# A change to a kernel

A Trainium2 kernel in raw Bass. Each change is traced through the code before it is run; then its result is given, and at the end why.

## The inputs

The reference program's inputs, by name, type and shape:

~~~text
x: float32 [3125, 256]
src: int32 [100000]
dst: int32 [100000]
edge_attr_32: float32 [100000, 32]
edge_type_3: int32 [100000]
L0_gnn_W_layer: float32 [256, 256]
L0_gnn_b_layer: float32 [256]
L0_gnn_w_a1: float32 [1, 256]
L0_gnn_b_a1: float32 [1]
L0_gnn_w_a2: float32 [1, 256]
L0_gnn_b_a2: float32 [1]
L0_ffn_attention_mask: float32 [8, 1, 1, 256]
L0_ffn_wr: float32 [256, 1]
L0_ffn_br: float32 [1]
L0_ffn_w1: float32 [256, 1024]
L0_ffn_b1: float32 [1024]
L0_ffn_w2: float32 [1024, 256]
L0_ffn_b2: float32 [256]
L1_gnn_weights: float32 [3, 3, 256, 256]
L1_gnn_roots: float32 [3, 256, 256]
L1_gnn_biases: float32 [3, 256]
L1_gnn_edge_w: float32 [32, 256]
L1_gnn_edge_b: float32 [256]
L1_ffn_Wr: float32 [256, 8]
L1_ffn_br: float32 [8]
L1_ffn_W1: float32 [8, 256, 512]
L1_ffn_b1: float32 [8, 512]
L1_ffn_W2: float32 [8, 512, 256]
L1_ffn_b2: float32 [8, 256]
L1_ffn_gamma: float32 [256]
L1_ffn_beta: float32 [256]
~~~

## The kernel

This version passes the check below. Parts that the changes do not touch are left out, as marked.

~~~python
import math
from contextlib import ExitStack
import concourse.bass as bass
from concourse import mybir
FP32 = mybir.dt.float32
BF16 = mybir.dt.bfloat16
FP16 = mybir.dt.float16
INT32 = mybir.dt.int32
ALU = mybir.AluOpType
ACT = mybir.ActivationFunctionType
X_AXIS = mybir.AxisListType.X
ds = bass.ds
P = 128
# ... lines 14 to 19 left out
EP, EC = 125, 800
R = 3
# ... lines 22 to 27 left out
BKT_A, BKT_B = NT, R * NT
def slots_tiles(buckets):
    return -(-((E + buckets * (P - 1)) // P) // 8) * 8
TA, TB = slots_tiles(BKT_A), slots_tiles(BKT_B)
QB = TB // 4
TURN = 8
XG = 4
AHEAD = 4
# ... lines 36 to 39 left out
RANKED_BESIDE = RANKED_FIRST + PAIRS // 4
# ... lines 41 to 50 left out
def build(nc, t, out):
    ctx = ExitStack()
    with ctx:
# ... lines 54 to 56 left out
        def S(name):
            if name not in sems:
                sems[name] = ctx.enter_context(nc.semaphore(name))
            return sems[name]
# ... lines 61 to 79 left out
            def did(self, ins):
                ins.then_inc(S(self.name), 1)
                self.n += 1
            def settle(self):
                self.eng.wait_ge(S(self.name), self.n)
            def run(self, ins):
                self.did(ins)
                self.settle()
# ... lines 88 to 103 left out
        acc_mem = sb("acc_mem", [P, (BKT_B + 1) * AC])
# ... lines 105 to 118 left out
        iota = sb("iota", [P, P])
        iota_col = sb("iota_col", [P, 1])
        iota_b = sb("iota_b", [P, P], BF16)
        ident = sb("ident", [P, P])
# ... lines 123 to 135 left out
        base_sb = acc_mem[:, o:o + 8 * BKT_B]; o += 8 * BKT_B
        base_r = acc_mem[:, o:o + 8 * BKT_B]; o += 8 * BKT_B
        base_p = [acc_mem[:, o + k * 4 * BKT_B:o + (k + 1) * 4 * BKT_B].bitcast(BF16) for k in range(3)]; o += 12 * BKT_B
# ... lines 139 to 142 left out
        winbc = acc_mem[:, o:o + TB]; o += TB
        fill = acc_mem[:, o:o + 8 * RW]; o += 8 * RW
        kring = acc_mem[:, o:o + 4 * 192].bitcast(BF16).rearrange("p (k c) -> p k c", k=4); o += 4 * 192
        prod = [acc_mem[:EP, o + k * 384:o + (k + 1) * 384] for k in range(2)]; o += 2 * 384
        slotg = acc_mem[:EP, o:o + 40]; o += 40
        pick = acc_mem[:EP, o:o + 80].bitcast(BF16); o += 80
        slotf = acc_mem[:EP, 0:EC]
        lone = acc_mem[:EP, 0:AHEAD * 256].bitcast(FP16).rearrange("p (h k s) -> p h k s", h=AHEAD, k=4)
        lput = acc_mem[:EP, AHEAD * 256:AHEAD * 768].bitcast(FP16).rearrange("p (h k v s) -> p h k v s", h=AHEAD, k=4, v=2)
        acc_end = (BKT_B + 1) * AC
        EREC = acc_end - 80 * RW - 2 * 640
        assert o <= EREC, o
        erec = acc_mem[:, EREC:EREC + 80 * RW].rearrange("p (h c w) -> p h c w", h=4, c=20)
        attr_in = acc_mem[:EP, EREC + 80 * RW:acc_end].rearrange("p (h c f) -> p h c f", h=2, f=F_ATTR)
        late_mem = [sort_mem[:, 7 * EC // 2 + k * 20 * RW:7 * EC // 2 + (k + 1) * 20 * RW] for k in range(4)]
        late_mem += [z(1650, 20 * RW), sb("late_rec", [P, 20 * RW])]
        late_recs = [m_.rearrange("p (c w) -> p c w", w=RW) for m_ in late_mem]
        held = xnt_mem[:, 0:BKT_A * EC // 2].bitcast(BF16)
        kringL = z(2460, 768, BF16).rearrange("p (k c) -> p k c", k=4)
        prodL = [z(3228 + k * 384, 384)[:EP] for k in range(2)]
        slotgL = z(3996, 20)[:EP]
        slot_i, row_i = (z(4016 + k * 20, 20, INT32)[:EP] for k in range(2))
# ... lines 165 to 170 stand in the diff
        padv = xn_mem[:, 2 * TA + TA // 2 + 4:3 * TA + TA // 2 + 4]
        assert AHEAD * 768 + 4 * TA <= 8 * EC
        tone = [m_.bitcast(FP16).rearrange("p (k t) -> p k t", k=4) for m_ in
                [xn_mem[:EP, h * 2 * TA:(h + 1) * 2 * TA] for h in range(2)] +
                [acc_mem[:EP, AHEAD * 768 + h * 2 * TA:AHEAD * 768 + (h + 1) * 2 * TA] for h in range(2)]]
        o = 4 * TA
        o += TA
        tx = xn_mem[:, o:o + TA]; o += TA
        winA = xn_mem[0:1, o:o + TA].bitcast(INT32); o += TA
        assert o <= NT * D
        htab = xt_mem[:, 0:NT * HC].rearrange("p (t c) -> p t c", c=HC)
        wl = z(32, 2 * D).rearrange("p (k d) -> p k d", k=2)
        xtr = z(544, 2 * D).rearrange("p (h c) -> p h c", h=2)
        dots = z(1056, 5 * D).rearrange("p (t d) -> p t d", d=D)
        tbl = z(32, 2 * TA).rearrange("p (t c) -> p t c", c=2)
        fm = z(4060, 160).rearrange("p (h n) -> p h n", h=2)
        o = 0
        seg1 = xt_mem[:, o:o + 3 * 512].bitcast(BF16).rearrange("p (h k s) -> p h k s", h=3, k=8); o += 3 * 512
        vsel = xt_mem[:, o:o + 1024].rearrange("p (k s) -> p k s", k=8); o += 1024
        segw = xt_mem[:, o:o + 1024].rearrange("p (k s) -> p k s", k=8); o += 1024
        onet = xt_mem[:, o:o + 2 * 1024].rearrange("p (h k s) -> p h k s", h=2, k=8); o += 2 * 1024
        assert o <= NT * HC
# ... lines 193 to 226 left out
        at = x_mem[:, 0:TURN * P].rearrange("p (h n) -> p h n", h=TURN)
# ... lines 228 to 234 left out
        same, weighed, before_ = (winbc[:BKT_B, k * 80:k * 80 + BKT_B] for k in range(3))
        attc = z(768, 256).rearrange("p (h n) -> p h n", h=2)
# ... lines 237 to 254 left out
        at_d = dram("at_d", [P, QB * P])
        x2_d = dram("x2_d", [NP_, D])
        baseB_d, baseA_d = dram("baseB_d", [3, EC * BKT_B], BF16), dram("baseA_d", [3, EC * BKT_A], BF16)
        SORT_B = dict(nb=BKT_B, T=TB, cols=5, bodies=EC // 20, key=keyB, base_d=baseB_d, n=0)
        SORT_A = dict(nb=BKT_A, T=TA, cols=10, bodies=EC // 40, key=keyA, base_d=baseA_d, n=1)
        GROUPS_B, GROUPS_A = EC // 5, EC // 10
        BODIES = EC // 20
# ... lines 262 to 264 left out
        def hot_late(g):
            return kringL[:, g % 4, :5 * BKT_B]
        def late_bank(g):
            return bank[4 + g % 2 if g < 4 * RANKED_BESIDE else 7][:EP, :5 * BKT_B]
# ... lines 269 to 271 left out
        def late_step(g):
            return 3 + 3 * (g - 4 * RANKED_BESIDE)
# ... lines 274 to 277 left out
        def _(sp):
# ... lines 279 to 285 left out
            for k, name in enumerate(("L0_gnn_b_layer", "L0_gnn_w_a1", "L0_gnn_w_a2")):
                sp.dma_start(vecs[:, k, :], t[name].rearrange("(a d) -> a d", a=1).broadcast_to([P, D]))\
                    .then_inc(S("att_w_loaded"), 16)
            for k, name in enumerate(("L0_gnn_b_a1", "L0_gnn_b_a2")):
                sp.dma_start(small[:, 320 + k:321 + k], t[name].rearrange("(a d) -> a d", a=1).broadcast_to([P, 1]))\
# ... lines 291 to 293 left out
            for q in range(0, TB // 8, 27):
                n = min(27, TB // 8 - q)
                sp.dma_start(rows8[:, q:q + n, :], fill.rearrange("p (a c) -> p a c", a=1).broadcast_to([P, n, 8 * RW]))\
# ... lines 297 to 303 left out
            def load_rows(i):
                for h in range(2):
                    if i:
                        sp.wait_ge(S("rankedB"), 4 * i + 2 * h - 2)
                    rows = baseB_d[:, (2 * i + h) * 10 * BKT_B:(2 * i + h + 1) * 10 * BKT_B].rearrange("s (k c) -> s k c", k=2)
                    sp.dma_start(kringL[EP:, 2 * h:2 * h + 2, :5 * BKT_B], rows).then_inc(S(f"row{h}"), 16)
# ... lines 310 to 322 left out
            sp.dma_start(be_f, t["L1_gnn_edge_b"].rearrange("(a d) -> a d", a=1).broadcast_to([P, D]))\
# ... lines 324 to 329 left out
            def feed(l, Q):
                h = Q % TURN
                if Q >= TURN:
# ... lines 333 to 336 left out
                    sp.wait_ge(S("seg_ready"), l * QB + Q - TURN + 1)
                elif l:
                    sp.wait_ge(S("attr_packed"), QB)
                    for x_ in range(XG):
                        sp.wait_ge(S(f"landed{x_}"), landed_before(l, x_))
                    sp.wait_ge(S("seg_ready"), l * QB)
                sp.dma_start(rec[h].rearrange("p k w -> p (k w)"),
                             recs[:, Q * 4 * RW:(Q + 1) * 4 * RW]).then_inc(S(f"fed{h}"), 16)
            def store_at(Q):
                sp.wait_ge(S("attr_ready"), Q + 1)
                sp.dma_start(at_d[:, Q * P:(Q + 1) * P], at[:, Q % TURN, :]).then_inc(S(f"at_moved{Q % TURN}"), 16)
            def load_at(l, Q):
# ... lines 349 to 351 left out
                sp.wait_ge(S("projected"), l * QB + max(0, Q - TURN + 1))
                sp.dma_start(at[:, h, :], at_d[:, Q * P:(Q + 1) * P]).then_inc(S(f"at_moved{h}"), 16)
# ... lines 354 to 394 left out
            sp.dma_start(vecs[:, 0:LAYERS, :], t["L1_gnn_biases"].rearrange("(a l) d -> a l d", a=1).broadcast_to([P, LAYERS, D]))\
                .then_inc(S("layer_w_loaded"), 16)
            for l in range(LAYERS):
                lag = LAG if l == 0 else 0
                for Q in range(TURN, QB + lag):
                    if Q < QB:
# ... lines 401 to 405 left out
                    for i in range(NT):
                        if Q == min(READY[i] + TURN - 2, QB - 1):
# ... lines 408 to 410 left out
                if l < LAYERS - 1:
# ... lines 412 to 414 left out
                    for i in range(NT):
                        if READY[i] + TURN + 8 >= QB + lag:
# ... lines 417 to 420 left out
            for k, name in ((2, "L1_ffn_gamma"), (3, "L1_ffn_beta")):
                sp.dma_start(vecs[:, k, :], t[name].rearrange("(a d) -> a d", a=1).broadcast_to([P, D]))\
                    .then_inc(S("norm_w_loaded"), 16)
            sp.wait_ge(S("chosen"), 1)
            for c in range(2):
# ... lines 426 to 432 left out
                sp.dma_start(vecs[:, c, :], t["L1_ffn_b2"][ds(e, 1), :].broadcast_to([P, D])).then_inc(S("moe_w_loaded"), 16)
# ... lines 434 to 445 left out
        def _(pool):
# ... lines 447 to 450 left out
            for late in late_recs:
                g.memset(late, 0.0).then_inc(S("p_const"), 1)
            g.iota(addrB, pattern=[[1, EC]], base=P * TB - EP * EC, channel_multiplier=EC).then_inc(S("p_const"), 1)
            g.iota(iota, pattern=[[1, P]], base=0, channel_multiplier=0,
                   allow_small_or_imprecise_dtypes=True).then_inc(S("p_const"), 1)
            g.iota(iota_b, pattern=[[1, P]], base=0, channel_multiplier=0,
                   allow_small_or_imprecise_dtypes=True).then_inc(S("p_const"), 1)
            g.iota(iota_col, pattern=[[1, 1]], base=0, channel_multiplier=1,
                   allow_small_or_imprecise_dtypes=True).then_inc(S("p_const"), 1)
            g.iota(iotaT, pattern=[[1, TB]], base=0, channel_multiplier=0,
# ... lines 461 to 469 left out
            g.iota(fill.bitcast(INT32).rearrange("p (t c) -> p t c", c=RW)[:, :, W_SRC:W_SRC + 1], pattern=[[1, 8], [0, 1]],
# ... lines 471 to 498 left out
            for l in range(LAYERS):
# ... lines 500 to 508 left out
                def gather_x(i, quads=TURN):
                    for h in range(quads):
                        Q = TURN * i + h
                        pool.wait_ge(S(f"fed{h}"), fed_before(l, h) + i * 16 + 16)
                        if due(2 * Q - 2 * XG + 2):
                            pool.wait_ge(S("multiplied"), l * 2 * QB + 2 * Q - 2 * XG + 2)
# ... lines 515 to 523 left out
        def _(act):
# ... lines 525 to 536 left out
            def make_records(i):
# ... lines 538 to 541 left out
                a.activation(rec_[:, :, 0:F_ATTR], attr_in[:, i % 2, :, :], ACT.Copy).then_inc(S("attr_hi"), 1)
                a.activation(rec_[:, :, W_SRC].bitcast(INT32), itemB[:, 0, i * 20:(i + 1) * 20].bitcast(INT32), ACT.Copy)\
                    .then_inc(S("attr_hi"), 1)
                a.activation(rec_[:, :, W_SEG], itemB[:, 1, i * 20:(i + 1) * 20], ACT.Copy).then_inc(S("attr_hi"), 1)
# ... lines 546 to 558 left out
            def put_values(Q, h):
# ... lines 560 to 562 left out
                for k in range(4):
                    c = slice(4 * Q + k, 4 * Q + k + 1)
                    a.activation(lput[:, h, k, 0, :], lone[:, h, k, :], ACT.Copy, scale=dstm[:, c]).then_inc(S("values_put"), 1)
                    a.activation(lput[:, h, k, 1, :], lone[:, h, k, :], ACT.Copy, scale=segp[:, c]).then_inc(S("values_put"), 1)
# ... lines 567 to 571 left out
            def select(o):
                for k in range(8):
# ... lines 574 to 578 left out
                    a.activation(vsel[:, k, :], seg1[:, o % 3, k, :], ACT.Copy, scale=pay[:, o % 4, k, HC - 1:HC])\
                        .then_inc(S("v_ready"), 1)
            def weigh(o):
                act.wait_ge(S("weight_ready"), o + 1)
                for k in range(8):
                    if o:
                        act.wait_ge(S("att_summed"), 8 * (o - 1) + k + 1)
                    a.activation(segw[:, k, :], seg1[:, o % 3, k, :], ACT.Copy, scale=fm[:, o % 2, 64 + k:65 + k])\
                        .then_inc(S("weighted"), 1)
            def keep_turned(o):
# ... lines 589 to 591 left out
                a.activation(onet[:, o % 2, :, :].rearrange("p k s -> p (k s)"), turned_ps, ACT.Copy).then_inc(S("onet_ready"), 1)
# ... lines 593 to 608 left out
            def turn_all(n, lo=0, hi=NT):
                for tt in range(lo, hi):
                    act.wait_ge(S("xn_all"), n * NT + tt + 1)
                    a.activation(xt[:, :, tt * P:(tt + 1) * P], bank[tt % 2][:, :D].rearrange("p (k n) -> p k n", k=2), ACT.Copy)\
# ... lines 613 to 631 left out
            act.dma_start(vecs[:, 0, :], t["wr_mod"].rearrange("(a d) -> a d", a=1).broadcast_to([P, D]))\
                .then_inc(S("mod_v_loaded"), 16)
            act.dma_start(vecs[:, 1, :], t["L0_ffn_b2"].rearrange("(a d) -> a d", a=1).broadcast_to([P, D]))\
                .then_inc(S("mod_v_loaded"), 16)
            act.dma_start(br_sb, t["L0_ffn_br"].rearrange("(a d) -> a d", a=1).broadcast_to([P, 1]))\
                .then_inc(S("mod_v_loaded"), 16)
            sqrt_of_var(2)
            turn_all(0)
            act.wait_ge(S("mod_w_loaded"), 48)
            hidden(0, ACT.Gelu_apprx_tanh)
            sqrt_of_var(3)
            def clear_windows(w, n):
                a.activation(acc_mem[:, w * AC:(w + n) * AC], zero.broadcast_to([P, n * AC]), ACT.Copy)\
                    .then_inc(S("acc_cleared"), 1)
            act.wait_ge(S("x2_ready"), 1)
            for u in range(4):
                act.wait_ge(S(f"edges_put{u}"), BODIES // 4 * 320)
            for i in range(NT):
                clear_windows(R * i, R)
            clear_windows(BKT_B, 1)
            act.wait_ge(S("x2_moved"), 80)
            act.wait_ge(S("state_ready"), 5)
            for l in range(LAYERS):
                def copy_attr(Q, h, n):
                    act.wait_ge(S("rec_turned"), Q + 1)
                    if due(Q - TURN + 1):
# ... lines 658 to 664 stand in the diff
                        act.wait_ge(S("rec_turned"), Q - 1)
                    a.activation(attc[:, h % 2, :].rearrange("p (k f) -> p k f", k=4), rec[h][:, :, 0:F_ATTR], ACT.Copy)\
                        .then_inc(S("attr_packed"), 1)
                def relu(Q, h):
                    for j in range(2):
                        act.wait_ge(S("multiplied"), l * 2 * QB + 2 * Q + j + 1)
                        mm = msg[:, h % 2, 2 * j:2 * j + 2, :D]
                        a.activation(mm, mm, ACT.Relu).then_inc(S("msg_ready"), 1)
                def flatten(i):
                    n = l * NT + i
                    act.wait_ge(S("flushed_b"), l * TB + min(TB, 4 * READY[i]))
                    if l == 0:
                        act.wait_ge(S("inv_ready"), i + 1)
                    if n:
                        act.wait_ge(S("flat_turned"), 2 * n)
                    for r in range(R):
                        last = a.activation(flat[:, r, :], acc[:, R * i + r, :D], ACT.Copy,
                                            scale=inv[:, R * i + r:R * i + r + 1])
                    last.then_inc(S("flat_ready"), 1)
                def keep_flat_turned(i, b):
                    n = l * NT + i
                    act.wait_ge(S("flat_turned"), 2 * n + b + 1)
                    if n:
                        act.wait_ge(S("applied"), n)
                    a.activation(turned[:, b * 512:(b + 1) * 512], bank[7], ACT.Copy).then_inc(S("turn_copied"), 1)
# ... lines 690 to 694 left out
                for Q in range(QB + 6):
                    if Q < QB:
                        relu(Q, Q % TURN)
                    if l == 0 and Q + 4 < QB:
                        copy_attr(Q + 4, (Q + 4) % TURN, (Q + 4) // TURN)
                    if l == 0 and Q + 5 < QB:
# ... lines 701 to 725 left out
        def _(pe):
            m = nc.tensor
            pe.wait_ge(S("const_ready"), 1)
            def count(s):
# ... lines 730 to 743 left out
                for half in range(2):
                    pe.wait_ge(S("rows_copied"), n_ * 2 + half + 1)
                    G = s["bodies"] * 2
                    for c in range(cols):
                        last = m.transpose(bank[2 + half][:nb, c * G:(c + 1) * G], prod[half][:G, c * nb:(c + 1) * nb],
                                           ident[:G, :G])
# ... lines 750 to 761 left out
                for k in range(8):
                    last = m.transpose(bank[3][:100, k * nb:(k + 1) * nb] if k * nb + nb <= 512 else
                                       bank[4][:100, (k * nb - 450):(k * nb - 450) + nb],
                                       cum[:nb, k * 100:(k + 1) * 100], ident[:nb, :nb])
# ... lines 766 to 775 left out
            def rank_late(g):
# ... lines 777 to 782 left out
                m.matmul(late_bank(g), tri_b[:, :EP], hot_late(g), start=True, stop=True).then_inc(S("rankedB"), 1)
# ... lines 784 to 806 left out
            def turn_xn(tt):
                if due(tt - 1):
                    pe.wait_ge(S("xn_turn_copied"), tt - 1)
                for k in range(2):
                    last = m.transpose(bank[4 + 3 * (tt % 2)][:, k * P:(k + 1) * P], xn[:, tt, k * P:(k + 1) * P], ident)
# ... lines 812 to 826 left out
            m.transpose(bank[7][0:1, 0:P], gmin[:, 0:1], ident).then_inc(S("head_pe"), 1)
# ... lines 828 to 830 left out
            m.transpose(bank[7][:BKT_A, 0:P], a1, ident).then_inc(S("head_pe"), 1)
# ... lines 832 to 851 left out
            def turn_v(o, j):
# ... lines 853 to 855 left out
                for k in range(4):
                    last = m.transpose(bank[j][:, k * P:(k + 1) * P], vsel[:, 4 * j + k, :], ident)
                last.then_inc(S("v_turned"), 1)
            def turn_onehot(o):
# ... lines 860 to 862 left out
                for k in range(8):
                    last = m.transpose(turned_ps[:, k * P:(k + 1) * P], seg1[:, o % 3, k, :], ident_b)
# ... lines 865 to 881 left out
            for s_ in range(OCTS + 3):
# ... lines 883 to 900 left out
                for g in range(4 * RANKED_BESIDE, 4 * BODIES):
                    if s_ == late_step(g):
                        rank_late(g)
            def turn_all(n, ready, rows):
                for tt in range(NT):
# ... lines 906 to 908 left out
                    for k in range(2):
                        last = m.transpose(bank[tt % 2][:, k * P:(k + 1) * P], rows[:, tt, k * P:(k + 1) * P], ident)
# ... lines 911 to 936 left out
                            pe.wait_ge(S("tok_added"), n * NT + c * 4 + q - 3)
                        for j in range(8):
                            last = m.matmul(bank[4 + q][:, :D], hid_sb[:, h, j, q * P:(q + 1) * P], w2_sb[:, j, :],
                                            start=(j == 0), stop=(j == 7))
                        last.then_inc(S("tok_done"), 1)
                pe.wait_ge(S("xt_copied"), n * NT + NT)
                up(0, 512)
                up(1, 512)
                down(0, 0, 512)
                with pe.Fori(1, 3) as i:
                    up(2 * i, 512)
                    down(2 * i - 1, 1, 512)
                    up(2 * i + 1, 512)
                    down(2 * i, 0, 512)
                up(6, NP_ - 6 * 512)
                down(5, 1, 512)
                down(6, 0, NP_ - 6 * 512)
            turn_all(0, "xn2_ready", xn)
            pe.wait_ge(S("mod_w_loaded"), 48)
            two_products(0, choose=count_reached)
            for l in range(LAYERS):
                if l == 0:
# ... lines 959 to 968 stand in the diff
                        pe.wait_ge(S("attr_ready"), Q + 1)
                    else:
                        pe.wait_ge(S(f"at_moved{h}"), kept_before(l, h) + Q // TURN * 16 + 16)
                    if l or Q:
                        pe.wait_ge(S("multiplied"), l * 2 * QB + 2 * Q)
                    for k in range(4):
                        rows = slice(32 * k, 32 * k + 32)
                        m.matmul(proj[:, k, :D], one16[rows, :], wb[rows, :], start=True, stop=False)
                    for k in range(4):
                        rows = slice(32 * k, 32 * k + 32)
                        last = m.matmul(proj[:, k, :D], at[rows, h, :], we[rows, :], start=False, stop=True)
                    last.then_inc(S("projected"), 1)
                def sums(Q):
                    pe.wait_ge(S("seg_ready"), l * QB + Q + 1)
                    for k in range(4):
                        tile = 4 * Q + k
                        if k % 2 == 0:
                            pe.wait_ge(S("msg_ready"), l * 2 * QB + 2 * Q + k // 2 + 1)
                        if l or tile >= 2:
                            pe.wait_ge(S("flushed_b"), l * TB + max(0, tile - 1))
                        m.matmul(bank[5 + tile % 2][:, :AC], oneh[:, Q % 2, k, :], msg[:, Q % 2, k, :], start=True, stop=True)\
                            .then_inc(S("summed"), 1)
# ... lines 991 to 993 left out
                def turn_window(i, b):
# ... lines 995 to 1003 left out
                    for r in (2 * b, 2 * b + 1):
                        rows = flat[:, r, :] if r < R else xw[:, i % 2, :]
                        for c in range(2):
                            last = m.transpose(bank[7][:, (2 * (r % 2) + c) * P:(2 * (r % 2) + c + 1) * P], rows[:, c * P:(c + 1) * P], ident)
# ... lines 1008 to 1017 left out
                for Q in range(QB + 7):
                    if Q + 1 < QB:
                        project(Q + 1)
                    if Q < QB:
                        sums(Q)
                    if l == 0 and Q + 4 < QB:
# ... lines 1024 to 1028 left out
                            turn_window(i, 1)
                        if Q == step_of(i, 6):
                            apply(i)
            for tt in range(NT):
                pe.wait_ge(S("xn4_ready"), tt // 5 + 1)
                for k in range(2):
                    last = m.matmul(bank[4 + k][:, 0:1], x_sb[:, tt, k * P:(k + 1) * P], ones[:, 0:1],
                                    start=(tt == 0), stop=(tt == NT - 1))
            last.then_inc(S("rows_summed"), 1)
            pe.wait_ge(S("gate_w_loaded"), 32)
            pe.wait_ge(S("mean_ready"), 1)
            for k in range(2):
                last = m.matmul(bank[6][0:1, 0:NE], small[:, 490 + k:491 + k], wr_sb[:, k, :], start=(k == 0), stop=(k == 1))
            last.then_inc(S("logits_made"), 1)
            turn_all(1, "xn4_ready", x_sb)
            pe.wait_ge(S("top_ready"), 1)
            m.matmul(bank[5][:, 0:2], ones[0:1, :], gate[0:1, 56:58], start=True, stop=True).then_inc(S("top_spread"), 1)
            pe.wait_ge(S("moe_w_loaded"), 128)
            pe.wait_ge(S("moe_w_scaled"), 1)
            two_products(1)
        @block.vector
        def _(dve):
# ... lines 1051 to 1056 stand in the diff
            st.did(v.tensor_copy(iota_h, iotaT[:, :TA]))
            v.tensor_scalar(tri_b[:EP, :], iota[:EP, :], iota_col[:EP], None, ALU.is_gt).then_inc(S("const_ready"), 1)
            dve.wait_ge(S("ids_loaded"), 48)
            v.tensor_single_scalar(hi_i, src_i, 7, ALU.logical_shift_right).then_inc(S("dve_step"), 1); st.n += 1
            v.tensor_single_scalar(lo_i, src_i, 127, ALU.bitwise_and).then_inc(S("dve_step"), 1); st.n += 1
            st.did(v.tensor_copy(itemB[:, 0, :].bitcast(INT32), src_i))
            st.did(v.tensor_scalar(dstm, dst_i, float(-MID), None, ALU.add))
            st.settle()
            st.did(v.tensor_copy(keyA, hi_i))
            st.did(v.tensor_scalar(segp, lo_i, 1.0, None, ALU.add))
            st.settle()
            st.did(v.tensor_single_scalar(hi_i, dst_i, 7, ALU.logical_shift_right))
            st.did(v.tensor_single_scalar(lo_i, dst_i, 127, ALU.bitwise_and))
            st.settle()
            st.did(v.scalar_tensor_tensor(keyB, hi_i, float(R), rel_i, ALU.mult, ALU.add))
            st.did(v.tensor_copy(itemB[:, 1, :], lo_i))
            st.settle()
            dve.sem_inc(S("items_ready"), 1)
            def count(s):
                nb, cols, n_, T = s["nb"], s["cols"], s["n"], s["T"]
                before = n_ * GROUPS_B
                def onehot(k, q):
                    kr = hot(s, k, q)[:EP].rearrange("p (c b) -> p c b", b=nb)
                    io = iota_b[:EP, 0:nb].rearrange("p (a b) -> p a b", a=1).broadcast_to([EP, cols, nb])
                    ky = s["key"][:, ds(q * cols, cols)].rearrange("p (c a) -> p c a", a=1).broadcast_to([EP, cols, nb])
                    return v.tensor_tensor(kr, io, ky, ALU.is_equal)
# ... lines 1083 to 1091 left out
                if n_ == 0:
# ... lines 1093 to 1098 left out
                    st.run(v.tensor_scalar(same, iota[:nb, :nb], col(12), None, ALU.is_ge))
                    st.run(v.scalar_tensor_tensor(same, iota[:nb, :nb], col(13), same, ALU.is_lt, ALU.mult))
# ... lines 1101 to 1116 left out
                if n_ == 0:
# ... lines 1118 to 1121 left out
                    st.run(v.scalar_tensor_tensor(before_, bank[5][:nb, 64:64 + nb], float(P), iota[:nb, :nb], ALU.mult, ALU.add))
# ... lines 1123 to 1148 left out
                if n_ == 0:
                    st.run(v.tensor_copy(col(15), bank[2][:nb, 2:3]))
                    st.run(v.tensor_scalar(small[:nb, 16:16 + NT], iota[:nb, :NT], float(R), col(15), ALU.mult, ALU.is_equal))
# ... lines 1152 to 1165 left out
                        st.run(v.tensor_scalar(ordp.rearrange("a (i k) -> a i k", k=4)[:, :, k], bank[7][0:1, 0:NT], step, first,
                                               ALU.mult, ALU.add))
            def rank_A(i):
                for k in range(4):
                    q = i * 4 + k
                    dve.wait_ge(S("ranked"), q + 1)
                    v.tensor_tensor(prod[k % 2][:, :10 * BKT_A], bank[k % 2][:EP, :10 * BKT_A],
                                    hot(SORT_A, k, q)[:EP], ALU.mult).then_inc(S("rank_masked"), 1)
                    dve.wait_ge(S("rank_masked"), q + 1)
                    v.tensor_reduce(slotg[:, k * 10:(k + 1) * 10],
                                    prod[k % 2][:, :10 * BKT_A].rearrange("p (c b) -> p c b", b=BKT_A),
                                    X_AXIS, ALU.add).then_inc(S("rank_summed"), 1)
                dve.wait_ge(S("rank_summed"), i * 4 + 4)
                v.tensor_scalar(slotf[:, ds(i * 40, 40)], slotg[:, :40], 0.0, None, ALU.add).then_inc(S("slots_kept"), 1)
                dve.wait_ge(S("slots_kept"), i + 1)
            def split_slots():
                st.run(v.tensor_copy(hi_i, slotf))
                st.run(v.tensor_single_scalar(lo_i, hi_i, 127, ALU.bitwise_and))
                st.run(v.tensor_single_scalar(hi_i, hi_i, 7, ALU.logical_shift_right))
                st.did(v.tensor_copy(loA, lo_i))
                st.run(v.tensor_copy(tileA, hi_i))
            def late_onehot(g):
# ... lines 1188 to 1194 stand in the diff
            def late_product(g):
                dve.wait_ge(S("rankedB"), g + 1)
                if g >= 2:
                    dve.wait_ge(S("dve_step"), slots_step[g - 2])
                v.tensor_tensor(prodL[g % 2][:, :5 * BKT_B], late_bank(g), hot_late(g)[:EP], ALU.mult).then_inc(S("maskedB"), 1)
            def late_slots(g):
                dve.wait_ge(S("maskedB"), g + 1)
                st.did(v.tensor_reduce(slotgL[:, g % 4 * 5:g % 4 * 5 + 5],
                                       prodL[g % 2][:, :5 * BKT_B].rearrange("p (c b) -> p c b", b=BKT_B), X_AXIS, ALU.add))
                slots_step[g] = st.n
            def late_address(i):
                st.settle()
                st.run(v.tensor_copy(slot_i, slotgL))
                st.did(v.tensor_single_scalar(row_i, slot_i, 127, ALU.bitwise_and))
                st.run(v.tensor_single_scalar(slot_i, slot_i, 7, ALU.logical_shift_right))
                v.scalar_tensor_tensor(addrB[:EP, i * 20:(i + 1) * 20], row_i, float(TB), slot_i, ALU.mult, ALU.add)\
                    .then_inc(S("addr_ready"), 1)
            def late_group(g):
                late_product(g)
                late_slots(g)
                if g % 4 == 3:
                    late_address(g // 4)
# ... lines 1217 to 1276 left out
            for c, dst in ((1, a1), (2, a2)):
                for t0 in range(0, NT, 5):
                    vb = vecs[:, c:c + 1, :].broadcast_to([P, 5, D])
                    st.run(v.tensor_tensor(dots, htab[:, t0:t0 + 5, :D], vb, ALU.mult))
                    st.run(v.tensor_reduce(dst[:, t0:t0 + 5], dots, X_AXIS, ALU.add))
            st.did(v.tensor_scalar(a1, a1, small[:, 320:321], None, ALU.add))
            st.run(v.tensor_scalar(a2, a2, small[:, 321:322], None, ALU.add))
            st.run(v.tensor_reduce(gmin[:, 0:1], a2, X_AXIS, ALU.min, negate=True))
            dve.sem_inc(S("head_step"), 1)
            dve.wait_ge(S("head_pe"), 1)
            st.run(v.tensor_reduce(gmin[0:1, 1:2], bank[7][0:1, 0:P], X_AXIS, ALU.max))
            dve.sem_inc(S("head_step"), 1)
            dve.wait_ge(S("head_pe"), 2)
            st.run(v.tensor_copy(gmin[:, 1:2], bank[7][:, 256:257]))
            st.did(v.tensor_scalar(a1, a1, gmin[:, 1:2], None, ALU.subtract))
            st.run(v.tensor_scalar(htab[:, :, D + 1], a2, gmin[:, 1:2], None, ALU.add))
            dve.sem_inc(S("htab_ready"), 1)
            dve.wait_ge(S("head_pe"), 3)
            st.run(v.tensor_copy(a1t[:BKT_A, :], bank[7][:BKT_A, 0:P]))
            dve.sem_inc(S("head_step"), 1)
            dve.wait_ge(S("head_pe"), 4)
            st.did(v.tensor_scalar(winA, winbc[0:1, :TA], float(AC), None, ALU.mult))
            st.did(v.memset(tx[:, 0:1], 0.0))
            st.did(v.tensor_tensor(tx[:, 1:], winbc[:, 1:TA], winbc[:, :TA - 1], ALU.is_equal))
            st.run(v.tensor_scalar(fm[:, 0, 0:1], iota_col, 12.0, None, ALU.mult))
            late_body(7)
# ... lines 1303 to 1309 stand in the diff
                    v.tensor_scalar(tone[h][:, k, :], iota_h[:EP], tileA[:, 4 * Q + k:4 * Q + k + 1], None, ALU.is_equal)\
                        .then_inc(S("tiles_hot"), 1)
            for p in range(PAIRS):
                g = 4 * RANKED_FIRST + p
                late_onehot(g)
                hot_columns(2 * p, 2 * p % AHEAD)
                if p >= 2:
                    late_product(g - 2)
                hot_columns(2 * p + 1, (2 * p + 1) % AHEAD)
                if p >= 2:
                    late_slots(g - 2)
                    if (g - 2) % 4 == 3:
                        late_address((g - 2) // 4)
            for g in range(4 * RANKED_FIRST + PAIRS - 2, 4 * RANKED_FIRST + PAIRS):
                late_group(g)
            dve.wait_ge(S("column_put"), EC)
            dve.wait_ge(S("h_stored"), 16)
            halves = [(512 * b, min(512, TA - 512 * b)) for b in range(2)]
            for b, (lo_, n) in enumerate(halves):
                st.did(v.tensor_scalar(recS[:, lo_:lo_ + n], bank[2 + b][:, :n], -1.0, None, ALU.add))
            st.settle()
            st.run(v.tensor_scalar(padv, recS, -1.0, fm[:, 0, 0:1], ALU.is_equal, ALU.mult))
            for b, (lo_, n) in enumerate(halves):
                v.scalar_tensor_tensor(recI[:, lo_:lo_ + n], bank[b][:, :n], float(MID), padv[:, lo_:lo_ + n],
                                       ALU.add, ALU.add).then_inc(S("recI_ready"), 1)
            for b, (lo_, n) in enumerate(halves):
                st.did(v.tensor_copy(tbl[:, lo_:lo_ + n, 0], bank[6 + b][:, :n]))
            st.did(v.memset(acc_mem[:, :(BKT_A + 1) * AC], 0.0))
            st.settle()
# ... lines 1339 to 1345 stand in the diff
                dve.wait_ge(S("v_turned"), 2 * o + j + 1)
                v.tensor_reduce(fm[:, o % 2, 4 * j:4 * j + 4], bank[j].rearrange("p (k e) -> p k e", k=4), X_AXIS, ALU.max)\
                    .then_inc(S("v_maxed"), 1)
            def running_max(o):
                h, t8 = o % 2, slice(8 * o, 8 * o + 8)
                run_at = fm[:, h, 16:24]
                vm, run = (fm[:, h, c:c + 8] for c in (0, 8))
                new = tbl[:, t8, 1]
                dve.wait_ge(S("v_maxed"), 2 * o + 2)
                st.run(v.tensor_tensor_scan(run, tx[:, t8], vm, 0.0 if o == 0 else fm[:, 1 - h, 15:16], ALU.mult, ALU.max))
                st.run(v.tensor_tensor(run_at, run, tbl[:, t8, 0], ALU.add))
                v.scalar_tensor_tensor(new, run_at, 0.01, run_at, ALU.mult, ALU.max).then_inc(S("tbl_ready"), 1)
            def rescale(o):
                h = o % 2
                gap = fm[:, h, 56:64]
                dve.wait_ge(S("tbl_ready"), o + 1)
                if o:
                    st.run(v.tensor_tensor(gap, tbl[:, 8 * o - 1:8 * o + 7, 1], tbl[:, 8 * o:8 * o + 8, 1], ALU.subtract))
                else:
                    st.did(v.memset(gap[:, 0:1], 0.0))
                    st.run(v.tensor_tensor(gap[:, 1:], tbl[:, 0:7, 1], tbl[:, 1:8, 1], ALU.subtract))
                st.did(v.tensor_tensor(gap, gap, tx[:, 8 * o:8 * o + 8], ALU.mult))
# ... lines 1368 to 1390 left out
            for s_ in range(OCTS + 3):
                turns_, sums_ = 0 <= s_ - 1 < OCTS, 0 <= s_ - 2 < OCTS
                late = [g for g in range(4 * RANKED_BESIDE, 4 * BODIES) if s_ in (late_step(g), late_step(g) + 1)]
                if s_ >= 3:
                    wins = offsets_A(2 * (s_ - 3) + 1)
                    flush_A(s_ - 3, 4, wins)
                    flush_A(s_ - 3, 5, wins)
                if turns_:
                    maxima(s_ - 1, 0)
                if s_ >= 3:
                    flush_A(s_ - 3, 6, wins)
                if turns_:
                    maxima(s_ - 1, 1)
                if s_ >= 3:
                    flush_A(s_ - 3, 7, wins)
                if turns_:
                    running_max(s_ - 1)
                if sums_:
                    wins = offsets_A(2 * (s_ - 2))
                    flush_A(s_ - 2, 0, wins)
                if turns_:
                    rescale(s_ - 1)
                if sums_:
                    flush_A(s_ - 2, 1, wins)
                if s_ < OCTS:
                    one_hots(s_)
                if turns_:
                    logit_sum(s_ - 1)
                if sums_:
                    flush_A(s_ - 2, 2, wins)
                if turns_:
                    logit_leak(s_ - 1)
                    logit_less(s_ - 1)
                for g in late:
                    if s_ == late_step(g):
                        late_onehot(g)
                    else:
                        late_group(g)
                if sums_:
                    flush_A(s_ - 2, 3, wins)
            def offsets(Q):
                return nc.values_load_multi_w_load_instructions(
                    winB[0:1, 4 * Q:4 * Q + 4], [mybir.EngineType.DVE], min_val=0, max_val=BKT_B * AC,
                    skip_runtime_bounds_check_because="the windows are clamped to the spare one as they are packed")[1]
            def flush(Q, k, wins, bank_, summed, flushed, off):
                if due(Q * 4 + k):
                    dve.wait_ge(flushed, off + Q * 4 + k)
                if k % 2 == 0:
                    dve.wait_ge(summed, off + Q * 4 + k + 2)
                a_ = acc_mem[:, ds(wins[k], AC)]
# ... lines 1441 to 1458 left out
            for t0 in range(0, NT, 5):
                st.run(v.tensor_tensor(tok_dots, xn[:, t0:t0 + 5, :], vecs[:, 0:1, :].broadcast_to([P, 5, D]), ALU.mult))
# ... lines 1461 to 1479 left out
            def largest_reached(key, first):
                st.run(v.memset(prefix, 0.0))
                for n, unit in enumerate((4096.0, 256.0, 16.0, 1.0)):
                    st.run(v.tensor_scalar(bounds, iota[:, 1:16], unit, prefix, ALU.mult, ALU.add))
                    st.run(v.tensor_tensor(at_least, key.rearrange("p (a t) -> p a t", a=1).broadcast_to([P, 15, NT]),
                                           bounds.rearrange("p (d a) -> p d a", a=1).broadcast_to([P, 15, NT]), ALU.is_ge))
# ... lines 1486 to 1517 left out
            st.run(v.tensor_tensor(be_p[1], be_r, be_p[0], ALU.subtract))
            row = small[:, 0:1].bitcast(INT32)
            st.run(v.tensor_copy(row, iota_col))
            st.run(v.tensor_single_scalar(row, row, 31, ALU.bitwise_and))
            st.run(v.tensor_copy(small[:, 1:2], row))
            for c in range(3):
                st.run(v.tensor_scalar(small[:, 2 + c:3 + c], small[:, 1:2], float(c), None, ALU.is_equal))
            st.run(v.tensor_scalar(wb, wb, small[:, 2:3], None, ALU.mult))
            for c in range(2):
                st.run(v.scalar_tensor_tensor(wb, be_p[c], small[:, 3 + c:4 + c], wb, ALU.mult, ALU.add))
            st.run(v.memset(zero, 0.0))
            dve.sem_inc(S("edge_w_ready"), 1)
            for tt in range(NT):
                cf = coef[:, tt:tt + 1]
                y = token_tile(0, tt)
                st.run(v.scalar_tensor_tensor(y, y, cf, xn[:, tt, :], ALU.mult, ALU.add))
                st.run(v.tensor_tensor(x_sb[:, tt, :], x_sb[:, tt, :], y, ALU.add))
                if tt % 5 == 4:
                    dve.sem_inc(S("x2_group"), 1)
                norm_stats(x_sb, tt)
            st.settle()
            dve.sem_inc(S("x2_ready"), 1)
            layer_norm(3, xn, "state_ready", stats_made=True, group=5, order=NORM_ORDER)
# ... lines 1541 to 1557 stand in the diff
                    v.tensor_tensor(oneh[:, Q % 2, :, :], column_numbers.rearrange("p (a s) -> p a s", a=1).broadcast_to([P, 4, P]),
                                    rec[h][:, :, W_SEG:W_SEG + 1].broadcast_to([P, 4, P]), ALU.is_equal)\
                        .then_inc(S("seg_ready"), 1)
                def multiply(Q, j):
                    h = Q % XG
                    if j == 0:
                        dve.wait_ge(S(f"landed{h}"), landed_before(l, h) + Q // XG * 64 + 64)
                        if Q > 1:
                            dve.wait_ge(S("summed"), l * TB + 4 * Q - 4)
                        dve.wait_ge(S("projected"), l * QB + Q + 1)
                    v.tensor_tensor(msg[:, Q % 2, 2 * j:2 * j + 2, :D], proj[:, 2 * j:2 * j + 2, :D],
                                    xg[h][:, 2 * j:2 * j + 2, :], ALU.mult).then_inc(S("multiplied"), 1)
                def keep_counts(i):
                    dve.wait_ge(S("flushed_b"), l * TB + min(TB, 4 * READY[i]))
                    three = inv[:, R * i:R * i + R]
                    st.run(v.tensor_scalar(three, acc[:, R * i:R * i + R, D], 1.0, None, ALU.max))
                    st.run(v.reciprocal(three, three))
                    dve.sem_inc(S("inv_ready"), 1)
                def update(i):
                    n, h = l * NT + i, i % 2
                    dve.wait_ge(S("applied"), n + 1)
                    if n:
# ... lines 1580 to 1599 left out
                for Q in range(QB + 9):
                    if Q < QB:
                        multiply(Q, 0)
                        multiply(Q, 1)
                    if 0 < Q <= QB:
# ... lines 1605 to 1607 left out
                    if Q < QB:
                        compare(Q)
                    if 0 < Q <= QB:
# ... lines 1611 to 1630 left out
            row8 = iota[0:1, 0:8]
# ... lines 1632 to 1680 left out
            def scaled(t0):
                xx = x_sb[:, t0:t0 + 5, :]
                st.run(v.tensor_tensor(xx, xx, vecs[:, 2:3, :].broadcast_to([P, 5, D]), ALU.mult))
# ... lines 1684 to 1710 left out
~~~

## The check

Each version is built for the chip and then run in the instruction-level simulator with its race detector on. The run must end, and the outputs must be finite and agree with the reference within bounds. A version can fail by a data race, a semaphore race, a deadlock, NaN or inf, wrong values, a read of memory that it has not written, or a refusal by the build. The simulator fills memory that was never written with NaN and refuses most reads of bytes that still belong to an earlier tile.

## Change 1, to the kernel above

~~~diff
--- before.py
+++ after.py
@@ -165,6 +165,7 @@
         banks = ctx.enter_context(nc.psum_tensor("banks", [P, 8 * 512], FP32))[:]
         bank = [banks[:, 512 * k:512 * (k + 1)] for k in range(8)]
         turned_ps = bank[2].bitcast(BF16)
+        numbers, column_numbers = (bank[k][:, 3 * P:4 * P] for k in (7, 4))
         proj = banks[:, 0:2048].rearrange("p (k n) -> p k n", k=4)
         recI = xn_mem[:, 0:TA].bitcast(INT32)
         recS = xn_mem[:, TA:TA + TA // 2].bitcast(BF16)
@@ -658,7 +659,7 @@
                         act.wait_ge(S("projected"), Q - TURN + 1)
                     if due(n * 16):
                         act.wait_ge(S(f"at_moved{h}"), n * 16)
-                    a.activation(at[:, h, :], bank[4][:, h % 4 * P:(h % 4 + 1) * P], ACT.Copy).then_inc(S("attr_ready"), 1)
+                    a.activation(at[:, h, :], bank[4][:, Q % 3 * P:(Q % 3 + 1) * P], ACT.Copy).then_inc(S("attr_ready"), 1)
                 def pack_attr(Q, h, n):
                     act.wait_ge(S(f"fed{h}"), fed_before(l, h) + n * 16 + 16)
                     if due(Q - 1):
@@ -959,10 +960,10 @@
                     pe.wait_ge(S("edge_w_ready"), 1)
                     pe.wait_ge(S("tok_added"), NT)
                 def turn(Q):
-                    if Q >= 4:
-                        pe.wait_ge(S("attr_ready"), Q - 3)
+                    if Q >= 3:
+                        pe.wait_ge(S("attr_ready"), Q - 2)
                     pe.wait_ge(S("attr_packed"), Q + 1)
-                    m.transpose(bank[4][:, Q % 4 * P:(Q % 4 + 1) * P], attc[:, Q % 2, :], ident).then_inc(S("rec_turned"), 1)
+                    m.transpose(bank[4][:, Q % 3 * P:(Q % 3 + 1) * P], attc[:, Q % 2, :], ident).then_inc(S("rec_turned"), 1)
                 def project(Q):
                     h = Q % TURN
                     if l == 0:
@@ -1051,6 +1052,7 @@
             v = nc.vector
             st = Steps(dve, "dve_step")
             dve.wait_ge(S("p_const"), 14 + len(late_recs))
+            st.did(v.tensor_copy(numbers, iota))
             st.did(v.tensor_scalar(ident, iota, iota_col, None, ALU.is_equal))
             st.did(v.tensor_scalar(ident_b, iota, iota_col, None, ALU.is_equal))
             st.did(v.tensor_scalar(tri, iota, iota_col, None, ALU.is_gt))
@@ -1188,7 +1190,7 @@
                 if g >= 4:
                     dve.wait_ge(S("maskedB"), g - 3)
                 kr = hot_late(g)[:EP].rearrange("p (c b) -> p c b", b=BKT_B)
-                io = iota_b[:EP, 0:BKT_B].rearrange("p (a b) -> p a b", a=1).broadcast_to([EP, 5, BKT_B])
+                io = numbers[:EP, 0:BKT_B].rearrange("p (a b) -> p a b", a=1).broadcast_to([EP, 5, BKT_B])
                 ky = keyB[:, g * 5:g * 5 + 5].rearrange("p (c a) -> p c a", a=1).broadcast_to([EP, 5, BKT_B])
                 v.tensor_tensor(kr, io, ky, ALU.is_equal).then_inc(S("onehot2"), 1)
             slots_step = {}
@@ -1303,7 +1305,7 @@
             def hot_columns(Q, h):
                 if Q >= AHEAD:
                     dve.wait_ge(S("column_put"), 4 * (Q - AHEAD) + 4)
-                v.tensor_tensor(lone[:, h, :, :], iota_b[:EP].rearrange("p (a s) -> p a s", a=1).broadcast_to([EP, 4, P]),
+                v.tensor_tensor(lone[:, h, :, :], numbers[:EP].rearrange("p (a s) -> p a s", a=1).broadcast_to([EP, 4, P]),
                                 loA[:, 4 * Q:4 * Q + 4].rearrange("p (c a) -> p c a", a=1).broadcast_to([EP, 4, P]),
                                 ALU.is_equal).then_inc(S("lo_ready"), 1)
                 for k in range(4):
@@ -1339,7 +1341,7 @@
             def one_hots(o):
                 if o >= 3:
                     dve.wait_ge(S("weighted"), 8 * (o - 2))
-                v.tensor_tensor(seg1[:, o % 3, :, :], iota_b.rearrange("p (a s) -> p a s", a=1).broadcast_to([P, 8, P]),
+                v.tensor_tensor(seg1[:, o % 3, :, :], numbers.rearrange("p (a s) -> p a s", a=1).broadcast_to([P, 8, P]),
                                 recS[:, 8 * o:8 * o + 8].rearrange("p (c a) -> p c a", a=1).broadcast_to([P, 8, P]),
                                 ALU.is_equal).then_inc(S("oneh_ready"), 1)
             def maxima(o, j):
@@ -1541,17 +1543,14 @@
             for u in range(4):
                 dve.wait_ge(S(f"edges_put{u}"), BODIES // 4 * 320)
             st.did(v.memset(msg[:, :, :, D:AC], 1.0))
+            st.did(v.tensor_copy(column_numbers, iota))
             for k in range(4):
                 st.run(v.tensor_scalar(winB4[:, :, k], winpB, 7 * k, 127, ALU.logical_shift_right, ALU.bitwise_and))
             st.run(v.tensor_scalar(winB, winB, float(AC), None, ALU.mult))
             for l in range(LAYERS):
                 dve.wait_ge(S("acc_cleared"), NT + 1 + l * NT)
-                if l == 1:
-                    dve.wait_ge(S("attr_ready"), QB)
-                    st.run(v.tensor_copy(bank[4][:, :P], iota))
                 def flush_B(Q, k, wins):
                     flush(Q, k, wins, bank[5 + k % 2], S("summed"), S("flushed_b"), l * TB)
-                column_numbers = bank[4][:, :P] if l else iota
                 def compare(Q):
                     h = Q % TURN
                     dve.wait_ge(S(f"fed{h}"), fed_before(l, h) + Q // TURN * 16 + 16)
~~~

### Trace

1. The diff, hunk by hunk.
 - Two PSUM names: `numbers` = bank 7, columns 384..511; `column_numbers` = bank 4, columns 384..511.
 - `copy_attr`: ACT reads bank 4 at slot `Q % 3`, formerly `h % 4`.
 - `turn`: PE writes slot `Q % 3`; its wait becomes `attr_ready >= Q - 2` from Q = 3.
 - DVE start: `st.did(v.tensor_copy(numbers, iota))`.
 - `late_onehot`, `hot_columns`, `one_hots`: the number row comes from `numbers` instead of `iota_b`.
 - Before the layers: DVE copies `iota` into `column_numbers`; the layer-1 copy into bank 4 columns 0..127 and its `attr_ready` wait go.

2. Shapes. `k * nb - 450` at k = 6 gives BKT_B = 75, hence NT = 25. E itself is not printed; with E = 125 * 800, TA is 808 and TB is 856. No SBUF is added, and both new views lie inside the existing `banks`.

3. Are the operands legal? `numbers` is fp32 in PSUM and is written whole by a 4-byte `tensor_copy`. Each comparison takes one PSUM input and one SBUF input: `keyB`, `loA`, `recS`, or `rec`. The Trainium skill allows one PSUM tensor input per VectorE instruction. The outputs are in SBUF. The integers 0..127 are exact in fp32. This closes.

4. Are the numbers written before they are read? The DVE copy follows `p_const`, which covers `iota`. It is counted in `dve_step`, and a later `st.settle()` waits for that count before any late comparison. `column_numbers` is counted likewise, and the next `st.run` settles it before `compare(0)`. No unwritten read follows.

5. Three slots in bank 4. Q = 0, 1, 2 take columns 0..127, 128..255, 256..383; Q = 3 returns to slot 0 and waits `attr_ready >= 1`, which `copy_attr(0)` posts. A middle trip, Q = 20, uses slot 2, last used by 17, and waits 18: the copy of 17. The last, QB - 1 = 213, uses slot 0, last used by 210, and waits 211. ACT reads with the same index Q, so values match. Columns 384..511 are never written by `turn`.

6. Can the tighter wait deadlock? In the loop, PE at trip Q reaches `turn(Q + 4)` and needs the copy of Q + 1, which ACT issues at its trip Q - 3. ACT does not need that turn first. The prologue is left out, but the `attr_ready` wait of `turn(3)` needs only the copy of 0, and that needs only turn 0. `pack_attr(4)` asks for `rec_turned >= 3`, which turns 0, 1 and 2 give. No cycle appears.

7. Does the removed layer-1 wait protect anything else? It ordered the copy over columns 0..127 after ACT's last read. The new row is outside those columns. Attribute loads use `projected`, and record reuse has its own `fed`, `seg_ready` and `attr_packed` waits. The removal opens no byte overlap in the printed lines.

8. Does another printed writer destroy `numbers`? `late_bank` in bank 7 covers 5 * 75 = 375 columns, 0..374. `turn_xn` writes 0..255; the head transposes write 0..127, and column 256 is used once. The table read covers 296 columns of bank 7. The full-bank `turn_window` comes in the layers, after the last `one_hots`. A matmul with `start=True` clears only written-bits, not these data. The printed byte ranges are disjoint.

9. Is byte disjointness enough? The Trainium skill's PSUM page says that two engines on one bank and partition quadrant collide even at disjoint columns, and that the guard must be by bank. For bank 7, consider the first late group with g >= 4 * RANKED_BESIDE, at g0. `late_step(g0)` is 3. DVE issues `late_onehot(g0)` there, incrementing `onehot2`; PE issues `rank_late(g0)`, writing bank 7 partitions 0..124, columns 0..374.
 DVE next handles `flush_A` and goes to s_ = 4. It calls `one_hots(4)`, reading bank 7 columns 384..511 on all partitions, before `late_group(g0)` waits `rankedB >= g0 + 1`. `one_hots(4)` itself waits only `weighted >= 16`. No wait on `rankedB` makes this DVE read wait for PE's current write. The wait for `onehot2` on PE, if it is among the omitted lines, orders only the earlier one-hot.

10. Could other DVE waits before `one_hots(4)` imply that rank? They name `v_turned` and flush results. PE prints `rank_late` late in trip 3, after the main attention work. Some flush waits are left out, so this ordering is not wholly decided here. Bank 4 offers a clearer test.

11. In layer 0, `compare(Q)` waits for `fed`, then reads all of `column_numbers` in bank 4. Its preceding `multiply` waits `projected >= Q + 1` and `summed >= 4 * Q - 4`. PE has then finished `project(Q)`, but `turn(Q + 4)` comes at the end of PE trip Q. At Q = 10, `projected >= 11` comes from trip 9. `compare(10)` can run while PE does `turn(13)` at the end of trip 9 or, after `seg_ready` lets sums proceed, `turn(14)`. `turn` waits `attr_packed` and `attr_ready`, neither posted by DVE. PE writes bank 4 columns 128..255 at turn 13 (13 % 3 = 1) while DVE reads 384..511: same bank, all four quadrants.

12. Does a neighbour close that pair? `turn(13)` follows `sums(9)` and `project(10)`. DVE's wait on `projected >= 11` does not cover the later transpose. `summed >= 36` covers sums 0..8 only. At trip 1, DVE waits `projected >= 2`, and `compare(1)` can meet `turn(4)`. At the end, turn 213 is issued in PE trip 209, before `compare(213)` can pass; the exposure covers the preceding trips.

13. ACT is a second party. `copy_attr(Q + 4)` reads bank 4 after `rec_turned >= Q + 5`, and DVE's `compare` waits on no `attr_ready`. Formerly layer 0 used SBUF `iota`, and the bank-4 number row was read only after `attr_ready >= QB`. The change therefore brings DVE into a bank actively written by PE and read by ACT. The skill counts even read against read as a collision.

14. Weighing: values, slot reuse and waits close. The layer-0 `compare` against `turn` and `copy_attr` in bank 4 does not close at bank granularity; bank 7 adds a possible instance in attention. Every accessed byte range is disjoint, so a detector that tests only bytes would let it pass. The check includes bank conflicts among data races, so the forecast is an unordered PSUM bank conflict.

Verdict before the run: it fails with a data race (chance of passing: 42 in 100).

### Result

The version failed with a data race.

~~~text
PsumBankConflict: PSUM bank conflict (core 0): PE WRITE(banks) and the earlier DVE WRITE(banks) both use PSUM bank 4, partitions 0-31, and nothing orders them: the earlier instruction is DVE instruction #4590 and engine PE is only synchronized with DVE instructions through #4588.
Prior Instruction I-66370 : DVE TensorCopy out=[dt.float32@banks_set+2432:[[4096, 128], [1, 128]]] in=[dt.float32@iota_set:[[128, 128], [1, 128]]]  update:S[dve_step]++1
Current Instruction I-36321 :  PE Matmult wait:S[attr_packed]>=1 out=[dt.float32@banks_set+2048:[[4096, 128], [1, 128]]] in=[dt.float32@ident_set:[[128, 128], [1, 128]], dt.float32@z_mem_set+768:[[5500, 128], [1, 128]]] start_tensor_calc=True stop_tensor_calc=True is_transpose=True tile_size=(128, 128) tile_position=(0, 0)  update:S[rec_turned]++1
~~~

## Trying a fix

`turn(0)` (`attr_packed` >= 1, offset 2048: bank 4, columns 0..127) meets the DVE copy of `iota` at offset 2432, which is 2048 + 384: the added `v.tensor_copy(column_numbers, iota)`. PE is synchronized through DVE #4588, while the copy is #4590. `edge_w_ready` is posted before the copy, so it gives no cover. Behind this lie the reads of steps 11 to 13: `compare(Q)` may meet `turn(Q + 3)` or `copy_attr(Q + 3)`.

This repair orders the copy before `turn(0)`, and each layer-0 compare after the last bank-4 turn and its ACT copy. `sums(Q)` already waits for compare Q before `turn(Q + 4)`. A second `edge_w_ready` increment and an `attr_ready` wait close both gaps and keep the PSUM row; the other banks are busy in the layers too.

~~~diff
--- before.py
+++ after.py
@@ -958,5 +958,5 @@
             for l in range(LAYERS):
                 if l == 0:
-                    pe.wait_ge(S("edge_w_ready"), 1)
+                    pe.wait_ge(S("edge_w_ready"), 2)
                     pe.wait_ge(S("tok_added"), NT)
                 def turn(Q):
@@ -1544,5 +1544,6 @@
                 dve.wait_ge(S(f"edges_put{u}"), BODIES // 4 * 320)
             st.did(v.memset(msg[:, :, :, D:AC], 1.0))
-            st.did(v.tensor_copy(column_numbers, iota))
+            st.run(v.tensor_copy(column_numbers, iota))
+            dve.sem_inc(S("edge_w_ready"), 1)
             for k in range(4):
                 st.run(v.tensor_scalar(winB4[:, :, k], winpB, 7 * k, 127, ALU.logical_shift_right, ALU.bitwise_and))
@@ -1554,4 +1555,6 @@
                 def compare(Q):
                     h = Q % TURN
+                    if l == 0:
+                        dve.wait_ge(S("attr_ready"), min(Q + 4, QB))
                     dve.wait_ge(S(f"fed{h}"), fed_before(l, h) + Q // TURN * 16 + 16)
                     v.tensor_tensor(oneh[:, Q % 2, :, :], column_numbers.rearrange("p (a s) -> p a s", a=1).broadcast_to([P, 4, P]),
~~~

The copy is settled before PE's second count. `compare(Q)` follows `copy_attr(Q + 3)`, and `turn(Q + 4)` follows `compare(Q)` through `sums(Q)`, so bank 4 has one user at a time. The risk is deadlock: `turn(Q + 3)` follows `sums(Q - 1)`, which needs `flushed_b` >= 4 * Q - 2; the left-out lines before compare likely flush those two tiles. Bank 7 gave no report before the layers. No semaphore or memory is added, so passing is more likely than not. Chance of passing: 73 in 100.

The patched version passed the check.

The pass confirms that ordering the fill and layer-0 compares cures the bank-4 fault; the patched version was not run on a chip. The forecast guessed that left-out lines flush two tiles before `compare`; the run met no deadlock, but shows no such lines. The patch keeps the PSUM row and gives up layer-0 overlap of compares with bank-4 turns and copies. No run tested any hunk alone.

## Why change 1 failed

The deciding rule, a guard by bank and quadrant rather than by address, is in the Trainium skill's PSUM page. Before the change, layer 0 compared with SBUF `iota`, and the bank-4 row was filled only for `l == 1`, after all of layer 0's ACT copies. The same page says overlapping accesses raise `PSUM_COLLISION`, with colliding writes mostly dropped and reads returning wrong data, so a run on a chip could give wrong data whenever they overlap.

The trace in hindsight. The forecast was right. Steps 11 to 13 decided it: the bank-4 row shares its bank with `turn`, and DVE has no matching wait. The reported pair is earlier than theirs. Step 4 checked the filling copy only against DVE's later reads.

Step 11 is false in "or, after `seg_ready` lets sums proceed, `turn(14)`": `sums(10)` waits `seg_ready >= 11`, posted when `compare(10)` completes, and `turn(14)` follows it on PE. The `turn(13)` pair stands; no run reported it.

The doubt of steps 9 and 10 on bank 7 rested on left-out lines. The patched version leaves those bank-7 reads as they were and passes, so the check found no fault in them.

To carry over. When constants move into spare columns of a PSUM bank, check the write that fills them, as well as the reads, against every other engine's use of that bank and quadrant; disjoint columns do not help.
